# A change to a kernel

A Trainium2 kernel in raw Bass. Each change is traced through the code before it is run; then its result is given, and at the end why.

## The inputs

From the reference program:

~~~python
kernel_name = 'mk_macaron_d1_jaxref_r4_fe6fb5'
~~~

The reference program's inputs, by name, type and shape:

~~~text
L0_attn_u: float32 [2, 1024, 512]
L0_attn_W_in: float32 [2320, 512]
L0_attn_conv_w: float32 [1280, 1, 4]
L0_attn_conv_b: float32 [1280]
L0_attn_dt_bias: float32 [16]
L0_attn_A_log: float32 [16]
L0_attn_D: float32 [16]
L0_attn_norm_w: float32 [1024]
L0_attn_W_out: float32 [512, 1024]
L0_ffn_W_router: float32 [512, 8]
L0_ffn_We_gate: float32 [8, 512, 352]
L0_ffn_We_up: float32 [8, 512, 352]
L0_ffn_We_down: float32 [8, 352, 512]
L0_ffn_Ws_gate: float32 [512, 704]
L0_ffn_Ws_up: float32 [512, 704]
L0_ffn_Ws_down: float32 [704, 512]
~~~

## The kernel

This version passes the check below. Parts that the changes do not touch are left out, as marked.

~~~python
import concourse.bass as bass
from concourse import mybir
P = 128
D = 512
KD = D // P
TOK = 2048
NT = TOK // P
NB = 4
TB = NT // NB
BATCH = 2
BPB = NB // BATCH
TPB = NT // BATCH
NE = 8
FE = 352
NS = 2
NX = NE + NS
TOPK = 2
TS = 2 * P
NTL = (TOPK * TOK + NE * (TS - 1)) // TS
SJ = NS * NB // 2
JOBS = SJ + NTL + SJ
SETS = NS + NTL + NS
FCH = [(0, 128), (128, 128), (256, 96)]
NF = len(FCH)
HEADS = 16
HD = 64
DI = HEADS * HD
KI = DI // P
NCH = 10
TAPS = 4
WU = 256
NWU = 9
HG = 4
GH = HEADS // HG
EPS = 1e-5
ROUTE = 0.5
DECAY_FLOOR = -120.0
MASKED = -30000.0
HALVES = [(0, 0), (0, 1), (1, 0)]
LOG1P = [1.0 / (2 * k + 1) for k in range(1, 9)]
PLAN = ("ffn", "mixer", "ffn")
class Chain:
    def __init__(self, eng, sem):
        self.eng, self.sem, self.count, self.turn = eng, sem, 0, 0
    def mark(self, ins):
        ins.then_inc(self.sem, 1)
        self.count += 1
    def join(self):
        self.eng.wait_ge(self.sem, self.turn + self.count)
    def step(self, ins):
        self.mark(ins)
        self.join()
    def enter(self, i, per_turn):
        self.turn, self.start, self.per_turn = i * per_turn, self.count, per_turn
    def leave(self, turns):
        assert self.count - self.start == self.per_turn, self.count - self.start
        self.count += (turns - 1) * self.per_turn
        self.turn = 0
def program(nc, x, w_router, w_gate, w_up, w_down, w_in, w_dt, conv, heads, norm_w, w_out, out):
    routed_x = nc.dram_tensor("routed_x", (NTL * TS, D), mybir.dt.float32, kind="Internal").ap()
    routed_y = nc.dram_tensor("routed_y", (NTL * TS, D), mybir.dt.float32, kind="Internal").ap()
    F, R, B16, U32 = mybir.dt.float32, mybir.dt.float32r, mybir.dt.bfloat16, mybir.dt.uint32
    ACT, ALU, AX = mybir.ActivationFunctionType, mybir.AluOpType, mybir.AxisListType
    def sb(name, shape, dt=F):
        return nc.alloc_sbuf_tensor(name, shape, dt)
    def sem(name):
        return nc.alloc_semaphore(name)
    def each(ap, n):
        return ap.rearrange("p (a o) -> p a o", o=1).broadcast_to([P, ap.shape[1], n])
    def some(ap, n):
        return ap.rearrange("p (o a) -> p o a", o=1).broadcast_to([P, n, ap.shape[1]])
    X = sb("X", [P, NT, D])
# ... lines 73 to 106 left out
    arena = nc.sbuf_base
    def placer(start):
        at = [(start + 63) // 64 * 64]
        def place(name, shape, dt=F):
            size = {F: 4, R: 4, U32: 4, B16: 2}[dt]
            for n in shape[1:]:
                size *= n
            t = nc.alloc_sbuf_tensor_at(name, shape, dt, offset=at[0])
            at[0] += (size + 63) // 64 * 64
            return t
        return place
    ff = placer(arena)
    g_raw = ff("g_raw", [P, KD, FE])
    u_raw = ff("u_raw", [P, KD, FE])
# ... lines 121 to 126 left out
    xn = ff("xn", [P, NT, D])
    xs0 = ff("xs0", [P, 2, KD, D], R)
    xs1 = ff("xs1", [P, 2, KD, D], R)
    xs = [xs0, xs1]
    xn_at, xs0_at, xs1_at = (t[:].tensor.manual_sbuf_range[0] for t in (xn, xs0, xs1))
    r_a = ff("r_a", [P, NT, NE])
    r_b = ff("r_b", [P, NT, NE])
# ... lines 134 to 141 left out
    yg = nc.alloc_sbuf_tensor_at("yg", [P, 2, TOPK, D], F, offset=xn_at + 8 * D * 2)
    ys = nc.alloc_sbuf_tensor_at("ys", [P, 2, 2, D], F, offset=xs0_at)
    xgT = nc.alloc_sbuf_tensor_at("xgT", [P, 2, 2, KD, TS], R, offset=xs1_at)
    mx = placer(arena)
    NQ = TB * HEADS
    zs = mx("zs", [P, TB, DI])
# ... lines 148 to 150 left out
    L = mx("L", [P, HEADS, P])
    GB = mx("GB", [P, 2 * P])
# ... lines 153 to 159 left out
    d_e = mx("d_e", [P, NQ])
    d_z = mx("d_z", [P, NQ])
    d_q = mx("d_q", [P, NQ])
    d_p = mx("d_p", [P, NQ])
    dts = mx("dts", [P, NQ])
    d_a = mx("d_a", [P, NQ])
    ncs = mx("ncs", [P, NQ])
    w_raw = mx("w_raw", [P, 2, KD, WU])
    S = mx("S", [P, 2, DI])
    acc = mx("acc", [P, 2, D])
    xn_m = acc
    yT = mx("yT", [P, 2, KI, P], R)
    wdt_raw = mx("wdt_raw", [P, KD, HEADS])
    wdt = mx("wdt", [P, 2, KD, HEADS], R)
    halo = mx("halo", [P, NCH, TAPS - 1])
    ssq = mx("ssq", [P, 2])
    rs = mx("rs", [P, 2])
    aparts = mx("aparts", [P, 3, NQ], B16)
    ecs = mx("ecs", [P, NQ])
    dec = mx("dec", [P, NQ])
    wd = mx("wd", [P, NQ])
    mx_x = placer(xs0_at)
    xb = mx_x("xb", [P, 2, KD, D], R)
    w_hl = mx_x("w_hl", [P, 2, 2, KD, WU], R)
    pre = mx_x("pre", [P, 2, TAPS - 1 + D])
    place_of = lambda t: t[:].tensor.manual_sbuf_range
    assert place_of(zs)[1] <= place_of(d_raw)[1] and place_of(wo)[1] <= place_of(u_hl)[1]
    assert place_of(w_raw) == place_of(xg) and place_of(acc)[0] >= place_of(yg)[1]
    assert place_of(wdt_raw)[0] >= xn_at + 3 * TB * D * 4 and place_of(wd)[1] <= xs0_at
    assert place_of(g_raw)[1] <= place_of(zs)[0] + 2 * DI * 4 and place_of(u_raw)[1] <= place_of(zs)[0] + 3 * DI * 4
    assert place_of(xb) == place_of(xs0) and place_of(w_hl) == place_of(xs1)
    bank = [nc.alloc_psum_tensor(f"bank{i}", [P, 512], F) for i in range(8)]
    s_x = [sem(f"s_x{b}") for b in range(NB)]
    s_const = sem("s_const")
    c_pool = sem("c_pool")
    c_dve = sem("c_dve")
    c_act = sem("c_act")
    s_ready = sem("s_ready")
    READY = 6
    s_bf = sem("s_bf")
    s_out = sem("s_out")
    l_var = sem("l_var")
    l_rstd = sem("l_rstd")
    l_xn = sem("l_xn")
    l_tp = sem("l_tp")
    l_hi = sem("l_hi")
    l_lo = sem("l_lo")
    n_var = sem("n_var")
    n_rstd = sem("n_rstd")
    n_xn = sem("n_xn")
    n_tp = sem("n_tp")
    n_cp = sem("n_cp")
# ... lines 212 to 220 left out
    b_tp = sem("b_tp")
    b_hi = sem("b_hi")
    b_lo0 = sem("b_lo0")
    b_lo1 = sem("b_lo1")
    f_graw, f_uraw, f_draw = sem("f_graw"), sem("f_uraw"), sem("f_draw")
# ... lines 226 to 297 left out
    EVEN, ODD = (NTL + 1) // 2, NTL // 2
    LATE_BANKS = ((NTL * NF) % 2, 2 + (NTL * NF) % 2, 6, 7)
    SECOND = (0, 1, 1, 0)
    PAIRS = [range(t, t + 2) for t in range(TB, NT, 2)]
    def phase_counts(k):
        return PLAN[:k].count("ffn"), PLAN[:k].count("mixer")
    def wait_residual(eng, k):
        nf, nm = phase_counts(k)
        if k and PLAN[k - 1] == "ffn":
            eng.wait_ge(f_acc, nf * 2 * SJ * TB)
            eng.wait_ge(g_add, nf * TOPK * NT)
        elif k:
            eng.wait_ge(m_res, nm * NT)
    def loop_waits(eng, i):
        def after(s, n, each_turn, unit=1):
            if n <= 0:
                return
            eng.wait_ge(s, (i * each_turn + n) * unit)
        def settle(*sems):
            for s, each_turn in sems:
                eng.wait_ge(s, i * each_turn + each_turn)
        return after, settle
    block = nc.Block()
    with block:
        @block.sync
        def _(sp):
            def load_x(b):
                sp.dma_start(X[:, b * TB:(b + 1) * TB, :], x[:, b * TB:(b + 1) * TB, :]).then_inc(s_x[b], 16)
# ... lines 326 to 329 left out
            def ffn(k):
                nf, nm = phase_counts(k)
                g0 = nf * SETS
                def load_piece(piece, e):
                    ds = bass.ds(e, 1)
                    if piece == 0:
                        sp.dma_start(g_raw[:], w_gate[ds].rearrange("o p c n -> p (o c) n")).then_inc(f_graw, 16)
                    elif piece == 1:
                        sp.dma_start(u_raw[:], w_up[ds].rearrange("o p c n -> p (o c) n")).then_inc(f_uraw, 16)
                    else:
                        sp.dma_start(d_raw[:, 0:2, :], w_down[ds, 0:2 * P, :].rearrange("o (c p) n -> p (o c) n", p=P))\
                            .then_inc(f_draw, 16)
                        sp.dma_start(d_raw[0:FE - 2 * P, 2, :], w_down[ds, 2 * P:FE, :].rearrange("o p n -> p (o n)"))\
                            .then_inc(f_draw, 16)
                def load(e, g):
                    for piece in range(3):
                        sp.wait_ge(f_wlo, g * 3 - 2 + piece)
                        load_piece(piece, e)
                def rows(j, q):
                    sp.dma_start(xg[:, q], routed_x[bass.ds(j * TS, TS), :].rearrange("(a p) n -> p a n", p=P))\
                        .then_inc(t_xg[q], 16)
                for piece in range(3):
                    if k and piece < 2:
                        sp.wait_ge(m_yg, nm * NT - 2 + piece)
                    elif k:
                        wait_residual(sp, k)
# ... lines 356 to 399 left out
            for k, what in enumerate(PLAN):
                (ffn if what == "ffn" else mixer)(k)
            for b in range(NB):
                wait_residual(sp, len(PLAN))
                sp.dma_start(out[:, b * TB:(b + 1) * TB, :], X[:, b * TB:(b + 1) * TB, :]).then_inc(s_out, 16)
            sp.wait_ge(s_out, NB * 16)
        @block.gpsimd
        def _(pool):
# ... lines 408 to 431 left out
            pool.wait_ge(s_ready, READY)
            def rsqrt_ln(tiles, signal):
                n = tiles.stop - tiles.start
                own.step(pool.tensor_tensor(rstd[:, tiles], rstd[:, tiles], eps[:].broadcast_to([P, n]), ALU.add))
                pool.tensor_tensor(rstd[:, tiles], rstd[:, tiles], mhalf[:, 0:n], ALU.pow).then_inc(signal, 1)
            def ffn(k):
                nf, nm = phase_counts(k)
                g0 = nf * SETS
                def weights(piece, g, parity):
                    raw, hl = ((g_raw, g_hl), (u_raw, u_hl), (d_raw, d_hl))[piece]
                    pool.wait_ge(f_whi, g * 3 + (piece + 1))
                    if piece < 2:
                        pool.tensor_tensor(hl[:, parity, 1], raw[:], hl[:, parity, 0].bitcast(F), ALU.subtract)\
                            .then_inc(f_wlo, 1)
                    else:
                        fw = FE - 2 * P
                        pool.tensor_tensor(hl[:, parity, 1, 0:2], raw[:, 0:2], hl[:, parity, 0, 0:2].bitcast(F),
                                           ALU.subtract)
                        pool.tensor_tensor(hl[0:fw, parity, 1, 2], raw[0:fw, 2], hl[0:fw, parity, 0, 2].bitcast(F),
                                           ALU.subtract).then_inc(f_wlo, 1)
                for b in range(NB):
                    pool.wait_ge(n_var, nf * NB + b + 1)
                    rsqrt_ln(slice(b * TB, (b + 1) * TB), n_rstd)
                    if b < 3:
                        weights(b, g0, 0)
                for piece in range(3):
                    weights(piece, g0 + 1, 1)
                pool.wait_ge(n_slot, 2 * (nf + 1))
                pool.wait_ge(n_xn, (nf + 1) * NT)
                pool.wait_ge(d_zero, 16)
                for c in range(TOPK * NT):
                    pool.indirect_dma_start(routed_x, slot_rows(c), xn[:, c % NT], None).then_inc(d_sc, 16)
                for piece in range(3):
                    weights(piece, g0 + NS, 0)
                with pool.Fori(0, NTL // 2) as i:
                    for q in range(2):
                        for piece in range(3):
                            weights(piece, i * 2 + (g0 + NS + q + 1), (q + 1) % 2)
                for piece in range(3):
                    weights(piece, g0 + NS + NTL, 1)
                pool.wait_ge(t_st[0], (nf + 1) * EVEN * 16 + ST0)
                pool.wait_ge(t_st[1], (nf + 1) * ODD * 16 + ST0)
                pool.wait_ge(t_tp, (nf + 1) * NTL * 2)
                for t in range(NT):
# ... lines 476 to 483 left out
            def mixer(k):
                nf, _ = phase_counts(k)
                for q in range(TB):
                    pool.wait_ge(l_var, q + 1)
                    rsqrt_ln(slice(q, q + 1), l_rstd)
                pool.wait_ge(m_whi, 1)
                pool.tensor_tensor(w_hl[:, 0, 1], w_raw[:, 0], w_hl[:, 0, 0].bitcast(F), ALU.subtract).then_inc(m_wlo, 1)
                for piece in range(2):
                    pool.wait_ge(m_wo_hi, piece + 1)
# ... lines 493 to 495 left out
                def turn(i):
# ... lines 497 to 499 left out
                    def unit_lo(w):
                        after(m_whi, w + 1, BPB * NWU)
                        pool.tensor_tensor(w_hl[:, w % 2, 1], w_raw[:, w % 2], w_hl[:, w % 2, 0].bitcast(F),
                                           ALU.subtract).then_inc(m_wlo, 1)
                    def rms(n):
                        after(m_sq, n + 1, TPB)
                        it = slice(n % 2, n % 2 + 1)
                        own.step(pool.tensor_tensor(rs[:, it], ssq[:, it], by_di[:], ALU.mult))
                        own.step(pool.tensor_tensor(rs[:, it], rs[:, it], eps[:], ALU.add))
                        pool.tensor_tensor(rs[:, it], rs[:, it], mhalf[:, 0:1], ALU.pow).then_inc(m_rs, 1)
                    for j in range(BPB):
# ... lines 511 to 515 left out
                        for q in range(TB):
                            n = j * TB + q
                            hq = slice(q * HEADS, (q + 1) * HEADS)
                            pool.wait_ge(l_var, i * TPB + (n + TB + 1))
                            rsqrt_ln(slice(q, q + 1), l_rstd)
                            after(m_dec, j + 1, BPB)
                            after(m_C, n, TPB)
# ... lines 523 to 546 left out
            for k, what in enumerate(PLAN):
                (ffn if what == "ffn" else mixer)(k)
        @block.scalar
        def _(act):
# ... lines 551 to 553 left out
            def split_hi(dst, src, signal):
                act.activation(dst, src, ACT.Copy).then_inc(signal, 1)
            def norm_w_out(chunks):
                act.wait_ge(m_wo_raw, 16)
                for c in chunks:
                    w = zs[:, c // 2, c % 2 * D:(c % 2 + 1) * D]
                    act.activation(w, w, ACT.Copy, scale=nw[:, c:c + 1]).then_inc(m_wo_n, 1)
            def first_hi(q):
                act.wait_ge(l_tp, q + 1)
                split_hi(xb[:, 0, :, q * P:(q + 1) * P], bank[4 + q][:].rearrange("p (c t) -> p c t", c=KD), l_hi)
            def ffn(k):
                nf, nm = phase_counts(k)
                g0, j0 = nf * SETS, nf * JOBS
                mixer_next = PLAN[k + 1:k + 2] == ("mixer",)
                wait_residual(act, k)
                def weights(piece, g, parity):
                    raw, hl, arrived, n = ((g_raw, g_hl, f_graw, 16), (u_raw, u_hl, f_uraw, 16),
                                           (d_raw, d_hl, f_draw, 32))[piece]
                    act.wait_ge(arrived, (g + 1) * n)
                    if piece < 2:
                        split_hi(hl[:, parity, 0], raw[:], f_whi)
                    else:
                        act.activation(hl[:, parity, 0, 0:2], raw[:, 0:2], ACT.Copy)
                        split_hi(hl[0:FE - 2 * P, parity, 0, 2], raw[0:FE - 2 * P, 2], f_whi)
                def x_copy(t):
                    n = nf * NT + t
                    act.wait_ge(n_tp, n + 1)
                    if t >= 2:
                        act.wait_ge(n_lg, n - 1)
                    act.activation(tmpT[t % 2][:], bank[5 + t % 3][:], ACT.Copy).then_inc(n_cp, 1)
                    if t < 2 * TB:
                        split_hi(xs[t // TB][:, 0, :, t % TB * P:(t % TB + 1) * P],
                                 bank[5 + t % 3][:].rearrange("p (c t) -> p c t", c=KD), b_hi)
                def chunk(job, c, par, width, before):
                    fw = FCH[c][1]
                    v = job * NF + c
                    act.wait_ge(f_gu, v + 1)
                    act.wait_ge(f_hlo, v - 1 + LO0)
                    act.activation(gate[0:fw, par, 0:width], bank[par][0:fw, 0:width], ACT.Silu).then_inc(f_silu, 1)
                    act.wait_ge(f_h, v + 1 + H0)
                    if c == 0 and before:
                        act.wait_ge(*before)
                    split_hi(hT[0:fw, 0, c, 0:width], gate[0:fw, par, 0:width], f_hhi)
                def x_hi(t, bk):
                    act.wait_ge(b_tp, nf * 2 * TB + t - 2 * TB + 1)
                    split_hi(xs[(t // TB + 1) % 2][:, 0, :, t % TB * P:(t % TB + 1) * P],
                             bank[bk][:].rearrange("p (c t) -> p c t", c=KD), b_hi)
                def rows_hi(j, q, banks):
                    for a in range(2):
                        act.wait_ge(t_tp, (j + nf * NTL) * 2 + (a + 1))
                        split_hi(xgT[:, q, 0, :, a * P:(a + 1) * P],
                                 bank[banks[a]][:].rearrange("p (c t) -> p c t", c=KD), t_hi)
                def results(j, q, before):
                    for a in range(2):
                        act.wait_ge(t_dn, (j + nf * NTL) * 2 + (a + 1 + DN0))
                        if a == 0:
                            act.wait_ge(t_st[q], before * 16 + ST0)
                        act.activation(ys[:, q, a], bank[4 + a][:], ACT.Copy).then_inc(t_y, 1)
                    act.wait_ge(t_y, (j + nf * NTL + 1) * 2 + Y0)
                    act.dma_start(routed_y[bass.ds(j * TS, TS), :].rearrange("(a p) n -> p a n", p=P), ys[:, q])\
                        .then_inc(t_st[q], 16)
# ... lines 615 to 619 left out
                for job in range(SJ):
                    for c in range(NF):
# ... lines 622 to 625 left out
                        if job == 0 and c == NF - 1:
                            act.wait_ge(n_lg, (nf + 1) * NT)
                        chunk(j0 + job, c, (job * NF + c) % 2, D, (f_dn, (nf * 2 * SJ + job) * TB) if job else None)
                        if job == 0:
                            weights(c, g0 + 1, 1)
# ... lines 631 to 639 left out
                def tile(j, q, half, last):
                    job = j + (j0 + SJ)
                    for c in range(NF):
                        chunk(job, c, (q * NF + c) % 2, TS, (t_dn, (j + nf * NTL) * 2 + DN0))
                        if c == 0 and not last:
                            rows_hi(j + 1, (q + 1) % 2, (6, 7))
                        if c < 2:
                            weights(c + 1, j + (g0 + NS + 1), (q + 1) % 2)
                        else:
                            weights(0, j + (g0 + NS + 2), q)
                    if last:
# ... lines 651 to 657 left out
                for job in range(SJ):
                    v = (SJ + NTL + job) * NF
                    for c in range(NF):
                        chunk(j0 + SJ + NTL + job, c, (v + c) % 2, D,
                              (f_dn, ((nf * 2 + 1) * SJ + job) * TB) if job else (t_dn, (nf + 1) * NTL * 2 + DN0))
                        if job == 0 and c < 2:
                            weights(c + 1, g0 + NS + NTL + 1, 0)
# ... lines 665 to 667 left out
                        if job == SJ - 2 and mixer_next:
                            norm_w_out(range(c * NF, min((c + 1) * NF, KI)))
                    if job == 0:
                        act.wait_ge(t_st[0], (nf + 1) * EVEN * 16 + ST0)
# ... lines 672 to 674 left out
            def mixer(k):
                nf, nm = phase_counts(k)
                act.wait_ge(m_wo_n, KI)
                act.wait_ge(f_gu, nf * JOBS * NF)
                act.wait_ge(m_raw[0], 16)
                split_hi(w_hl[:, 0, 0], w_raw[:, 0], m_whi)
                for piece in range(4):
                    split_hi(wo[:, 0, 2 * piece:2 * piece + 2], zs[:, piece].rearrange("p (k n) -> p k n", k=2), m_wo_hi)
                def turn(i):
                    after, settle = loop_waits(act, i)
                    def unit_hi(w):
                        after(m_raw[w % 2], w // 2 + 1, BPB * NWU // 2, unit=16)
                        if w >= 2:
                            jj, u = divmod(w - 2, NWU)
                            if u < 5:
                                after(m_cp, jj * NCH + 2 * u + 2, BPB * NCH)
                            else:
                                after(m_zp, jj * 8 + (u - 5) * 2 + 2, 8 * BPB)
                        split_hi(w_hl[:, w % 2, 0], w_raw[:, w % 2], m_whi)
                    def conv_in(n, c):
                        b = bank[c % 2]
                        after(m_cp, n + 1, BPB * NCH)
                        after(m_conv, n - 1, BPB * NCH)
                        act.activation(pre[:, c % 2, TAPS - 1:], b[:], ACT.Copy).then_inc(m_pre, 1)
                        after(m_xc, n - 1, BPB * NCH)
                        act.activation(acc[:, c % 2], b[:], ACT.Identity, bias=cw[:, c, TAPS:TAPS + 1],
                                       scale=cw[:, c, TAPS - 1:TAPS]).then_inc(m_pre2, 1)
                    def conv_out(n, c):
                        after(m_conv, n + 1, BPB * NCH)
                        act.activation(xc[:, c], acc[:, c % 2], ACT.Silu).then_inc(m_xc, 1)
                    def y_hi(n):
                        for half in range(2):
                            after(m_F, 2 * n + half + 1, 2 * TPB)
                            after(m_out, n, TPB)
                            split_hi(yT[:, 0, 4 * half:4 * half + 4],
                                     bank[6 + half][:].rearrange("p (c t) -> p c t", c=4), m_yhi)
                    def squares(n):
                        after(m_yg, n + 1, TPB)
                        after(m_rs, n - 1, TPB)
                        after(m_sq, n, TPB)
                        act.activation(ysq[:], y[:, n % 2], ACT.Square, accum_out=ssq[:, n % 2:n % 2 + 1]).then_inc(m_sq, 1)
                    for j in range(BPB):
                        for u in range(NWU):
                            w = j * NWU + u
                            unit_hi(w + 1)
                            if u < 5:
# ... lines 721 to 730 left out
                                if u == 1:
                                    after(m_dtT, j + 1, BPB)
                                    after(m_yd, j * TB, TPB)
                                    act.activation(dtT, bank[3][0:HEADS, :], ACT.Copy).then_inc(m_dtc, 1)
                            else:
                                if u == 5:
                                    conv_out(j * NCH + NCH - 1, NCH - 1)
# ... lines 738 to 755 left out
                        for q in range(TB):
# ... lines 757 to 773 left out
                            act.wait_ge(l_tp, i * TPB + (n + TB + 1))
                            split_hi(xb[:, 0, :, q * P:(q + 1) * P], bank[3][:].rearrange("p (c t) -> p c t", c=KD), l_hi)
                    y_hi(TPB - 1)
                    squares(TPB - 1)
# ... lines 778 to 784 left out
            for k, what in enumerate(PLAN):
                (ffn if what == "ffn" else mixer)(k)
        @block.vector
        def _(dve):
            own = Chain(dve, c_dve)
            def ln_stats(tiles, places, signal):
                for xt, s in zip(tiles, places):
                    own.mark(dve.bn_stats(stats[:, s, :], xt))
                own.join()
                dve.tensor_copy(carrier[:], mhalf[:, 0:1])
                for s in places:
                    own.mark(dve.bn_aggr(mv[:, s, :], stats[:, s, :]))
                own.join()
                dve.tensor_copy(rstd[:, places[0]:places[-1] + 1],
                                mv[:, places[0]:places[-1] + 1, 1:2].rearrange("p t o -> p (t o)")).then_inc(signal, 1)
            def ln_scale(dst, xt, s):
                return dve.tensor_scalar(dst, xt, mv[:, s, 0:1], rstd[:, s:s + 1], ALU.subtract, ALU.mult)
            def lo_half(hl_lo, value, hl_hi, signal):
                dve.tensor_tensor(hl_lo, value, hl_hi.bitcast(F), ALU.subtract).then_inc(signal, 1)
            def ffn(k):
                nf, nm = phase_counts(k)
                j0 = nf * JOBS
                wait_residual(dve, k)
                def block_stats(b):
                    if k == 0:
                        dve.wait_ge(s_x[b], 16)
                    tiles = range(b * TB, (b + 1) * TB)
                    ln_stats([X[:, t, :] for t in tiles], tiles, n_var)
                def block_scale(b):
                    dve.wait_ge(n_rstd, nf * NB + b + 1)
                    for t in range(b * TB, (b + 1) * TB):
                        ln_scale(xn[:, t], X[:, t, :], t).then_inc(n_xn, 1)
                def x_lo_first(tiles):
                    for t in tiles:
                        b = t // TB
                        at = slice(t % TB * P, (t % TB + 1) * P)
                        dve.wait_ge(b_hi, nf * NT + t + 1)
                        lo_half(xs[b][:, 1, :, at], bank[5 + t % 3][:].rearrange("p (c t) -> p c t", c=KD),
                                xs[b][:, 0, :, at], b_lo0)
                def shift_logits():
                    logits = bank[4][:, 0:NT * NE].rearrange("p (t e) -> p t e", e=NE)
                    dve.wait_ge(n_lg, (nf + 1) * NT)
                    own.step(dve.tensor_reduce(r_1[:], logits, AX.X, ALU.max))
                    dve.tensor_tensor(r_a[:], logits, each(r_1[:], NE), ALU.subtract).then_inc(n_sh, 1)
                def choose():
                    dve.wait_ge(n_ex, nf + 1)
                    own.step(dve.tensor_reduce(r_1[:], r_b[:], AX.X, ALU.add))
                    own.step(dve.reciprocal(r_2[:], r_1[:]))
                    own.step(dve.tensor_tensor(r_a[:], r_b[:], each(r_2[:], NE), ALU.mult))
                    for t in range(NT):
                        own.mark(dve.max(r_top[:, t], r_a[:, t]))
                    own.join()
                    for t in range(NT):
                        own.mark(dve.max_index(r_idx[:, t], r_top[:, t], r_a[:, t]))
                    own.join()
                    for slot in range(TOPK):
                        own.mark(dve.tensor_scalar(r_val[:, slot], r_top[:, :, slot], ROUTE, None, ALU.mult))
                        own.mark(dve.tensor_copy(r_exp[:, slot], r_idx[:, :, slot]))
# ... lines 843 to 846 left out
                def place_rows():
# ... lines 848 to 869 left out
                    own.step(dve.tensor_reduce(r_te[:], r_cmp[:], AX.X, ALU.add))
                    own.step(dve.tensor_scalar(r_te[:], r_te[:], float(NE - 1), None, ALU.min))
                    dve.tensor_copy(tile_e[:], r_te[:]).then_inc(n_slot, 1)
                def chunk(job, c, par, width):
                    fw = FCH[c][1]
                    v = job * NF + c
                    dve.wait_ge(f_silu, v + 1)
                    dve.tensor_tensor(gate[0:fw, par, 0:width], gate[0:fw, par, 0:width], bank[2 + par][0:fw, 0:width],
                                      ALU.mult).then_inc(f_h, 1)
                    dve.wait_ge(f_hhi, v + 1)
                    lo_half(hT[0:fw, 1, c, 0:width], gate[0:fw, par, 0:width], hT[0:fw, 0, c, 0:width], f_hlo)
                n_acc, n_add = [nf * 2 * SJ * TB], [nf * TOPK * NT]
                def residual_written():
                    dve.wait_ge(f_acc, n_acc[0])
                    dve.wait_ge(g_add, n_add[0])
                def add_shared(b):
                    for a in range(TB):
                        t = b * TB + a
                        dve.wait_ge(f_dn, n_acc[0] + 1)
                        residual_written()
                        dve.scalar_tensor_tensor(X[:, t, :], bank[4 + a][:], ROUTE, X[:, t, :], ALU.mult, ALU.add)\
                            .then_inc(f_acc, 1)
                        n_acc[0] += 1
                def add_routed(t):
                    dve.wait_ge(g_y[t % 2], (nf * NT // 2 + t // 2 + 1) * TOPK * 16)
                    for slot in range(TOPK):
                        residual_written()
                        dve.scalar_tensor_tensor(X[:, t, :], yg[:, t % 2, slot], r_val[:, slot, t:t + 1], X[:, t, :],
                                                 ALU.mult, ALU.add).then_inc(g_add, 1)
                        n_add[0] += 1
                def x_lo(t, bk):
                    dve.wait_ge(b_hi, nf * NT + t + 1)
                    lo_half(xs[(t // TB + 1) % 2][:, 1, :, t % TB * P:(t % TB + 1) * P],
                            bank[bk][:].rearrange("p (c t) -> p c t", c=KD),
                            xs[(t // TB + 1) % 2][:, 0, :, t % TB * P:(t % TB + 1) * P], b_lo1)
                def first_lo(q):
                    dve.wait_ge(l_hi, q + 1)
                    lo_half(xb[:, 1, :, q * P:(q + 1) * P], bank[4 + q][:].rearrange("p (c t) -> p c t", c=KD),
                            xb[:, 0, :, q * P:(q + 1) * P], l_lo)
                def rows_lo(j, q, banks):
                    for a in range(2):
                        dve.wait_ge(t_hi, (j + nf * NTL) * 2 + (a + 1))
                        lo_half(xgT[:, q, 1, :, a * P:(a + 1) * P],
                                bank[banks[a]][:].rearrange("p (c t) -> p c t", c=KD),
                                xgT[:, q, 0, :, a * P:(a + 1) * P], t_lo)
                block_stats(0)
                block_scale(0)
                block_stats(1)
                x_lo_first(range(TB))
                block_scale(1)
                block_stats(2)
                block_scale(2)
                for job in range(SJ):
                    for c in range(NF):
                        if job == 0 and c == 0:
                            x_lo_first(range(TB, 2 * TB))
                        if job == 0 and c == NF - 1:
                            shift_logits()
                        chunk(j0 + job, c, (job * NF + c) % 2, D)
                        if job == 0 and c == 0:
                            block_stats(3)
                            block_scale(3)
                    if job == 0:
                        choose()
                        place_rows()
                    if job < SJ - 1:
                        add_shared(job % 2)
                par = (SJ * NF) % 2
                rows_lo(0, 0, (par, 2 + par))
                add_shared((SJ - 1) % 2)
                def tile(j, q, last):
                    job = j + (j0 + SJ)
                    for c in range(NF):
                        chunk(job, c, (q * NF + c) % 2, TS)
                        if c == 0 and not last:
                            rows_lo(j + 1, (q + 1) % 2, (6, 7))
                with dve.Fori(0, NTL // 2) as i:
# ... lines 947 to 951 left out
                for job in range(SJ):
                    v = (SJ + NTL + job) * NF
                    to_mixer = job == SJ - 1 and PLAN[k + 1:k + 2] == ("mixer",)
                    for c in range(NF):
                        chunk(j0 + SJ + NTL + job, c, (v + c) % 2, D)
                        if to_mixer and c >= 1:
                            first_lo(2 * c - 2)
                            first_lo(2 * c - 1)
                        for q in range(2 * c, 2 * c + 2) if to_mixer and c < 2 else ():
                            dve.wait_ge(l_rstd, q + 1)
                            if q >= 2:
                                dve.wait_ge(l_tp, q - 1)
                            ln_scale(xn_m[:, q % 2], X[:, q, :], q).then_inc(l_xn, 1)
                        first = (job * NF + c - 2) * 2
                        for t in range(max(first, 0), min(first + 2, NT)):
                            add_routed(t)
                        if PLAN[k + 1:k + 2] == ("mixer",) and (job, c) == (SJ - 2, NF - 1):
# ... lines 969 to 975 left out
            def mixer(k):
                nf, nm = phase_counts(k)
                wait_residual(dve, k)
                def turn(i):
                    after, settle = loop_waits(dve, i)
                    def heads_of(ap):
                        return ap.rearrange("p (h d) -> p h d", d=HD)
                    def y_lo(n):
                        for half in range(2):
                            after(m_yhi, 2 * n + half + 1, 2 * TPB)
                            lo_half(yT[:, 1, 4 * half:4 * half + 4],
                                    bank[6 + half][:].rearrange("p (c t) -> p c t", c=4),
                                    yT[:, 0, 4 * half:4 * half + 4], m_ylo)
                    def residual(n):
                        xt = X[:, bass.ds(i * TPB + n, 1), :].rearrange("p o n -> p (o n)")
                        after(m_out, n + 1, TPB)
                        after(m_rs, n + 1, TPB)
                        dve.scalar_tensor_tensor(xt, bank[2][:], rs[:, n % 2:n % 2 + 1], xt,
                                                 ALU.mult, ALU.add).then_inc(m_res, 1)
                    for j in range(BPB):
                        def conv(c):
                            n = j * NCH + c
                            after(m_pre2, n + 1, BPB * NCH)
                            own.mark(dve.tensor_copy(pre[:, c % 2, 0:TAPS - 1],
                                                     halo[:, c] if j else zero[:].broadcast_to([P, TAPS - 1])))
                            if j < BPB - 1:
                                own.mark(dve.tensor_copy(halo[:, c], pre[:, c % 2, D:D + TAPS - 1]))
# ... lines 1003 to 1009 left out
                        def softplus():
                            three = lambda t: t[:].rearrange("p (q h) -> p q h", h=HEADS)
                            after(m_dtp, j + 1, BPB)
                            own.step(dve.tensor_tensor(three(d_x), bank[2][:, 0:NQ].rearrange("p (q h) -> p q h", h=HEADS),
                                                       some(hp[:, 0:HEADS], TB), ALU.add))
                            own.step(dve.tensor_scalar(d_q[:], d_x[:], -1.0, None, ALU.mult))
                            dve.tensor_tensor(d_z[:], d_x[:], d_q[:], ALU.min).then_inc(m_dx, 1)
                        def log1p():
                            three = lambda t: t[:].rearrange("p (q h) -> p q h", h=HEADS)
# ... lines 1019 to 1048 left out
                        for q in range(TB):
                            n = j * TB + q
                            hq = slice(q * HEADS, (q + 1) * HEADS)
                            HB = HEADS // 2
                            nxt = i * TPB + (n + TB)
# ... lines 1054 to 1057 left out
                            for half in range(2):
                                hs = slice(half * DI // 2, (half + 1) * DI // 2)
                                after(m_xt, 2 * n + half + 1, 2 * TPB)
                                if half == 0:
# ... lines 1062 to 1072 left out
                            for half in range(2):
                                hs = slice(half * DI // 2, (half + 1) * DI // 2)
                                ins = dve.tensor_tensor(heads_of(xD[:, hs]), heads_of(bank[4 + half][:]),
                                                        each(hp[:, 2 * HEADS + half * HB:2 * HEADS + (half + 1) * HB], HD),
# ... lines 1077 to 1094 left out
                            for half in range(2):
                                hs = slice(half * DI // 2, (half + 1) * DI // 2)
                                ins = dve.tensor_tensor(heads_of(y[:, n % 2, hs]), heads_of(bank[6 + half][:]),
                                                        each(ecs[:, q * HEADS + half * HB:q * HEADS + (half + 1) * HB], HD),
# ... lines 1099 to 1102 left out
                            dve.wait_ge(l_hi, i * TPB + (n + TB + 1))
                            lo_half(xb[:, 1, :, q * P:(q + 1) * P], bank[3][:].rearrange("p (c t) -> p c t", c=KD),
                                    xb[:, 0, :, q * P:(q + 1) * P], l_lo)
                            after(m_D, n + 1, TPB)
                            after(m_Sd, n + 1, TPB)
# ... lines 1108 to 1137 left out
            for k, what in enumerate(PLAN):
                (ffn if what == "ffn" else mixer)(k)
        @block.tensor
        def _(pe):
            pe.wait_ge(s_ready, READY)
            pe.wait_ge(s_bf, 1)
            pe.wait_ge(s_const, 64)
            def ffn(k):
                nf, nm = phase_counts(k)
                g0, j0 = nf * SETS, nf * JOBS
                wait_residual(pe, k)
                def transpose(bk, src, signal):
                    for c in range(KD):
                        ins = pe.transpose(bank[bk][:, c * P:(c + 1) * P], src[:, c * P:(c + 1) * P], ident[:])
                    ins.then_inc(signal, 1)
                def logits(t):
                    pe.wait_ge(n_cp, nf * NT + t + 1)
                    for c in range(KD):
                        ins = pe.matmul(bank[4][:, t * NE:(t + 1) * NE], tmpT[t % 2][:, c * P:(c + 1) * P], wr[:, c],
                                        start=(c == 0), stop=(c == KD - 1))
                    ins.then_inc(n_lg, 1)
                def transpose_x(tiles):
                    for t in tiles:
                        pe.wait_ge(n_xn, nf * NT + t + 1)
                        if t >= 3:
                            pe.wait_ge(n_cp, nf * NT + t - 2)
                            pe.wait_ge(b_lo0, nf * 2 * TB + min(t - 2, 2 * TB))
                        transpose(5 + t % 3, xn[:, t], n_tp)
                def router(half):
                    for t in PAIRS[half]:
                        logits(t)
                    if half + 1 < len(PAIRS):
                        transpose_x(PAIRS[half + 1])
                def ranks():
                    pe.wait_ge(n_msk, nf + 1)
                    pe.wait_ge(f_h, j0 * NF + 2 + H0)
                    rank = bank[1][:, 0:NT * NE]
                    pe.matmul(rank, stri_b[:], r_sum[:].rearrange("p t e -> p (t e)"), start=True, stop=False)
                    for t in range(NT - 1):
                        pe.matmul(bank[1][:, (t + 1) * NE:NT * NE].rearrange("p (t e) -> p t e", e=NE), ones_b[:],
                                  some(r_sum[:, t], NT - 1 - t), start=False, stop=(t == NT - 2))
                    for t in range(NT):
                        ins = pe.matmul(bank[1][:, NT * NE:NT * NE + NE], ones_b[:], r_sum[:, t],
                                        start=(t == 0), stop=(t == NT - 1))
                    ins.then_inc(n_rank, 1)
                def gate_up(job, c, par, wpar, x_of, width, beside=None):
                    f0, fw = FCH[c]
                    v = job * NF + c
                    pe.wait_ge(f_h, v - 1 + H0)
                    for part, (w, dst) in enumerate(((g_hl, bank[par]), (u_hl, bank[2 + par]))):
                        n = 0
                        for kc in range(KD):
                            for hw, hx in HALVES:
                                ins = pe.matmul(dst[0:fw, 0:width], w[:, wpar, hw, kc, f0:f0 + fw], x_of(hx, kc),
                                                start=(n == 0), stop=(n == 3 * KD - 1))
                                n += 1
                        if part == 1:
                            ins.then_inc(f_gu, 1)
                        if beside:
                            beside(2 * c + part)
                def down(job, c, wpar, tiles, free, signal):
                    fw = FCH[c][1]
                    pe.wait_ge(f_hlo, job * NF + (c + 1) + LO0)
                    for a in range(tiles):
                        if c == 0:
                            free(a)
                        for m, (hh, hw) in enumerate(HALVES):
                            ins = pe.matmul(bank[4 + a][:], hT[0:fw, hh, c, a * P:(a + 1) * P], d_hl[0:fw, wpar, hw, c],
                                            start=(c == 0 and m == 0), stop=(c == NF - 1 and m == 2))
                        if c == NF - 1:
                            ins.then_inc(signal, 1)
                n_acc = nf * 2 * SJ * TB
                transpose_x(range(2))
                for t in range(TB):
                    logits(t)
                    if t + 2 < TB:
                        transpose_x(range(t + 2, t + 3))
                transpose_x(PAIRS[0])
                for job in range(SJ):
                    b, wpar = job % 2, job // 2
                    x_of = lambda h, kc: xs[b][:, h, kc]
                    if job == 1:
                        pe.wait_ge(n_rcp, nf + 1)
                    pe.wait_ge(b_lo0, nf * 2 * TB + (b + 1) * TB)
                    pe.wait_ge(f_wlo, (g0 + wpar) * 3 + 2)
                    for c in range(NF):
                        gate_up(j0 + job, c, (job * NF + c) % 2, wpar, x_of, D, beside=router if job == 0 else None)
                    if job == SJ - 1:
                        par = (SJ * NF) % 2
                        pe.wait_ge(t_xg[0], (nf * EVEN + 1) * 16)
                        pe.wait_ge(f_h, (j0 + job) * NF + 2 + H0)
                        transpose(par, xg[:, 0, 0], t_tp)
                        transpose(2 + par, xg[:, 0, 1], t_tp)
                    def free(a):
                        if job == 0 and a == 0:
                            pe.wait_ge(n_sh, nf + 1)
                            pe.wait_ge(n_cp, (nf + 1) * NT)
                        if job:
                            pe.wait_ge(f_acc, n_acc + (job - 1) * TB + a + 1)
                    pe.wait_ge(f_wlo, (g0 + wpar) * 3 + 3)
                    for c in range(NF):
                        down(j0 + job, c, wpar, TB, free, f_dn)
                        if job == 0 and c == NF - 1:
                            ranks()
                def tile(j, q, last):
# ... lines 1243 to 1246 left out
                    gate_up(job, 0, (q * NF) % 2, q, x_of, TS)
                    if not last:
                        if q == 0:
                            pe.wait_ge(t_xg[1], (i + (nf * ODD + 1)) * 16)
                        else:
                            pe.wait_ge(t_xg[0], (i + (nf * EVEN + 2)) * 16)
                        pe.wait_ge(t_lo, (j + (nf * NTL + 1)) * 2)
# ... lines 1254 to 1263 left out
                    def free(a):
                        pe.wait_ge(t_y, (j + nf * NTL - 1) * 2 + (a + 1 + Y0))
# ... lines 1266 to 1272 left out
                for job in range(SJ):
# ... lines 1274 to 1279 left out
                    def first_block(half):
                        for q in {3: (0, 1), 5: (2, 3)}.get(half, ()):
                            pe.wait_ge(l_xn, q + 1)
                            pe.wait_ge(f_acc, n_acc + (SJ + job - 1) * TB + q + 1)
                            transpose(4 + q, xn_m[:, q % 2], l_tp)
                    for c in range(NF):
                        gate_up(j0 + SJ + NTL + job, c, (v + c) % 2, wpar, x_of, D, beside=first_block if to_mixer else None)
                    if job == 0:
                        pe.wait_ge(f_h, (j0 + SJ + NTL) * NF + 2 + H0)
                        for a in range(2):
                            transpose((v + 1) % 2 + 2 * a, xn[:, 3 * TB + a], b_tp)
                    def free(a):
                        if to_mixer:
                            pe.wait_ge(l_lo, a + 1)
                        elif job:
                            pe.wait_ge(f_acc, n_acc + (SJ + job - 1) * TB + a + 1)
                        elif a < 2:
                            pe.wait_ge(t_y, (nf + 1) * NTL * 2 + Y0)
                        else:
                            pe.wait_ge(b_lo1, nf * 2 * TB + TB)
                    pe.wait_ge(f_wlo, (g0 + NS + NTL + job // 2) * 3 + 3)
# ... lines 1301 to 1306 left out
            def mixer(k):
                def turn(i):
                    after, settle = loop_waits(pe, i)
                    def y_features(n):
                        after(m_yg, n + 1, TPB)
                        for half in range(2):
                            for c in range(4):
                                ins = pe.transpose(bank[6 + half][:, c * P:(c + 1) * P],
                                                   y[:, n % 2, (4 * half + c) * P:(4 * half + c + 1) * P], ident[:])
                            ins.then_inc(m_F, 1)
# ... lines 1317 to 1331 left out
                    for j in range(BPB):
                        pe.wait_ge(l_lo, i * TPB + (j + 1) * TB)
                        for u in range(NWU):
                            w = j * NWU + u
                            after(m_wlo, w + 1, BPB * NWU)
                            wt = w_hl[:, w % 2]
                            if u < 5:
                                for c in (2 * u, 2 * u + 1):
                                    n = j * NCH + c
                                    if c < 2:
                                        after(m_L, HG * j * TB, HG * TPB)
                                        after(m_pre2, j * NCH, BPB * NCH)
                                    else:
                                        after(m_pre2, n - 1, BPB * NCH)
                                    m = 0
# ... lines 1347 to 1408 left out
                        for q in range(TB):
# ... lines 1410 to 1416 left out
                            after(m_dtc, j + 1, BPB)
                            pe.wait_ge(l_lo, i * TPB + (n + TB))
                            pe.matmul(bank[3][:, 0:P], xc[:, 0, tt], xc[:, 1, tt], start=True, stop=True)
                            pe.transpose(bank[3][:, P:2 * P], xc[:, 0, tt], ident[:]).then_inc(m_G, 1)
# ... lines 1421 to 1471 left out
    def by_rows(w, rows=P):
        k = w.shape[-2] // rows
        return np.moveaxis(w.reshape(*w.shape[:-2], k, rows, w.shape[-1]), -3, -2)
    def experts(routed, shared):
        half = shared.shape[1] // NS
        return np.concatenate([routed, shared.reshape(D, NS, half).transpose(1, 0, 2)])
# ... lines 1478 to 1498 left out
def kernel(**inputs):
# ... lines 1500 to 1504 left out
    for name, a in arrange(inputs).items():
        a = np.ascontiguousarray(a)
        arrays[f"in_{name}"] = a
        args.append(nc.dram_tensor(f"in_{name}", a.shape, mybir.dt.from_np(a.dtype), kind="ExternalInput").ap())
    out = nc.dram_tensor("out", (P, NT, D), mybir.dt.float32, kind="ExternalOutput").ap()
# ... lines 1510 to 1513 left out
~~~

## The check

Each version is built for the chip and then run in the instruction-level simulator with its race detector on. The run must end, and the outputs must be finite and agree with the reference within bounds. A version can fail by a data race, a semaphore race, a deadlock, NaN or inf, wrong values, a read of memory that it has not written, or a refusal by the build. The simulator fills memory that was never written with NaN and refuses most reads of bytes that still belong to an earlier tile.

## Change 1, to the kernel above

~~~diff
--- before.py
+++ after.py
@@ -450,8 +450,9 @@
                         pool.tensor_tensor(hl[0:fw, parity, 1, 2], raw[0:fw, 2], hl[0:fw, parity, 0, 2].bitcast(F),
                                            ALU.subtract).then_inc(f_wlo, 1)
                 for b in range(NB):
-                    pool.wait_ge(n_var, nf * NB + b + 1)
-                    rsqrt_ln(slice(b * TB, (b + 1) * TB), n_rstd)
+                    if b or not nm:
+                        pool.wait_ge(n_var, nf * NB + b + 1 - nm)
+                        rsqrt_ln(slice(b * TB, (b + 1) * TB), n_rstd)
                     if b < 3:
                         weights(b, g0, 0)
                 for piece in range(3):
@@ -581,7 +582,7 @@
                     if t >= 2:
                         act.wait_ge(n_lg, n - 1)
                     act.activation(tmpT[t % 2][:], bank[5 + t % 3][:], ACT.Copy).then_inc(n_cp, 1)
-                    if t < 2 * TB:
+                    if nm * TB <= t < 2 * TB:
                         split_hi(xs[t // TB][:, 0, :, t % TB * P:(t % TB + 1) * P],
                                  bank[5 + t % 3][:].rearrange("p (c t) -> p c t", c=KD), b_hi)
                 def chunk(job, c, par, width, before):
@@ -811,14 +812,15 @@
                     tiles = range(b * TB, (b + 1) * TB)
                     ln_stats([X[:, t, :] for t in tiles], tiles, n_var)
                 def block_scale(b):
-                    dve.wait_ge(n_rstd, nf * NB + b + 1)
+                    if b or not nm:
+                        dve.wait_ge(n_rstd, nf * NB + b + 1 - nm)
                     for t in range(b * TB, (b + 1) * TB):
                         ln_scale(xn[:, t], X[:, t, :], t).then_inc(n_xn, 1)
                 def x_lo_first(tiles):
                     for t in tiles:
                         b = t // TB
                         at = slice(t % TB * P, (t % TB + 1) * P)
-                        dve.wait_ge(b_hi, nf * NT + t + 1)
+                        dve.wait_ge(b_hi, nf * NT + t + 1 - nm * TB)
                         lo_half(xs[b][:, 1, :, at], bank[5 + t % 3][:].rearrange("p (c t) -> p c t", c=KD),
                                 xs[b][:, 0, :, at], b_lo0)
                 def shift_logits():
@@ -898,7 +900,7 @@
                                                  ALU.mult, ALU.add).then_inc(g_add, 1)
                         n_add[0] += 1
                 def x_lo(t, bk):
-                    dve.wait_ge(b_hi, nf * NT + t + 1)
+                    dve.wait_ge(b_hi, nf * NT + t + 1 - nm * TB)
                     lo_half(xs[(t // TB + 1) % 2][:, 1, :, t % TB * P:(t % TB + 1) * P],
                             bank[bk][:].rearrange("p (c t) -> p c t", c=KD),
                             xs[(t // TB + 1) % 2][:, 0, :, t % TB * P:(t % TB + 1) * P], b_lo1)
@@ -912,10 +914,12 @@
                         lo_half(xgT[:, q, 1, :, a * P:(a + 1) * P],
                                 bank[banks[a]][:].rearrange("p (c t) -> p c t", c=KD),
                                 xgT[:, q, 0, :, a * P:(a + 1) * P], t_lo)
-                block_stats(0)
+                if not nm:
+                    block_stats(0)
                 block_scale(0)
                 block_stats(1)
-                x_lo_first(range(TB))
+                if not nm:
+                    x_lo_first(range(TB))
                 block_scale(1)
                 block_stats(2)
                 block_scale(2)
@@ -1161,7 +1165,7 @@
                         pe.wait_ge(n_xn, nf * NT + t + 1)
                         if t >= 3:
                             pe.wait_ge(n_cp, nf * NT + t - 2)
-                            pe.wait_ge(b_lo0, nf * 2 * TB + min(t - 2, 2 * TB))
+                            pe.wait_ge(b_lo0, nf * 2 * TB - nm * TB + min(t - 2, 2 * TB))
                         transpose(5 + t % 3, xn[:, t], n_tp)
                 def router(half):
                     for t in PAIRS[half]:
@@ -1218,7 +1222,10 @@
                     x_of = lambda h, kc: xs[b][:, h, kc]
                     if job == 1:
                         pe.wait_ge(n_rcp, nf + 1)
-                    pe.wait_ge(b_lo0, nf * 2 * TB + (b + 1) * TB)
+                    if nm and b == 0:
+                        pe.wait_ge(l_lo, TB + nm * NT)
+                    else:
+                        pe.wait_ge(b_lo0, nf * 2 * TB - nm * TB + (b + 1) * TB)
                     pe.wait_ge(f_wlo, (g0 + wpar) * 3 + 2)
                     for c in range(NF):
                         gate_up(j0 + job, c, (job * NF + c) % 2, wpar, x_of, D, beside=router if job == 0 else None)
~~~

### Trace

1. Hunks in order.
   - Pool `ffn`: for b=0 with nm=1 the `n_var` wait and `rsqrt_ln` go. Later targets drop by nm. Touches rstd[0:4], `n_var`, `n_rstd`.
   - `x_copy`: `split_hi` into xs only for `nm * TB <= t < 2 * TB`. Touches xs0, banks 5..7, `b_hi`.
   - `block_scale`: wait skipped for b=0 with nm=1, otherwise target less nm.
   - `x_lo_first`, `x_lo`: `b_hi` targets less nm*TB.
   - Vector start: `block_stats(0)` and `x_lo_first(range(TB))` only when nm=0.
   - Tensor `transpose_x`: `b_lo0` target less nm*TB.
   - Tensor job loop: for b=0 with nm=1 the wait is `l_lo >= TB + nm * NT`, otherwise `b_lo0` shifted.

2. Which calls change? PLAN is ffn, mixer, ffn, so k=0 has (nf, nm)=(0,0) and is identical. k=2 has (1,1). Only k=2 needs tracing.

3. `n_var` and `n_rstd`. k=0 leaves each at 4. In k=2, blocks 1, 2, 3 raise them to 5, 6, 7. Pool waits for `nf * NB + b + 1 - nm` = 5, 6, 7, and the vector engine waits for the same on `n_rstd`. Each target equals the increment of its own block, so no early pass and no missing count. Pool's `own` count is tracked as instructions are emitted, so the dropped step moves the count and its joins together.

4. `b_hi`. k=0 gives 8 from `x_copy` and 8 from `x_hi`, total 16. In k=2, `x_copy` gives one each for t=4..7 (17..20) and `x_hi` one each for t=8..15 (21..28). `x_lo_first` for t=4 waits 16+5-4=17, for t=7 waits 20. `x_lo` for t=8 waits 21, for t=15 waits 28. All exact.

5. `b_lo0`. k=0 leaves 8; k=2 adds 4. `transpose_x` waits 8-4+min(t-2,8): t=3 gives 5 and t=6 gives 8, both already met. Is bank 5+t%3 then overwritten too soon? Its previous occupant for t=6 is tile 3, which has no hi or lo split now; its only reader is the `tmpT` copy, covered by `n_cp >= nf * NT + t - 2` = 20, the fourth copy of this call. For t=7 the target is 9, the lo of tile 4 in the same bank 6. For t=10 and later it is 12, the final value. Gate/up of odd blocks waits 8-4+8=12. No target exceeds 12, and the bank reuse closes on `n_cp` and `b_lo0`.

6. `l_lo`. `first_lo` in k=0 supplies 4. The mixer's inner loop issues one `l_lo` per q: BATCH turns of TPB=8, 16 in all. Total 20 = `TB + nm * NT`. The mixer's tensor side waits only to `i * TPB + (n + TB)` = 19; with the total of 20 the new wait for 20 is reachable and really covers the last lo write. Even jobs 0 and 2 both use it.

7. What do the bytes in xs0 hold then? The mixer writes `xb[:, 0, :, q * P:...]` and `xb[:, 1, ...]`, and an assert says `place_of(xb) == place_of(xs0)`. Shapes agree, [P,2,KD,D] float32r, and the column position q*P matches t%TB*P. The last four fills come in turn 1, j=1, n=4..7, with `nxt = i * TPB + (n + TB)` = 16..19. X has 16 tiles, so these cannot be used unmapped as X indices. The mapping lies in lines 1054 to 1057, left out. The printed counts show that the lookahead runs there: Pool waits `l_var` to 20, scalar waits `l_tp` to 20, vector waits `l_hi` to 20. A cyclic mapping gives tiles 0..3, which is block 0 of the next ffn; a clamp would give other tiles. The printed lines do not decide it, and no printed line contradicts the cyclic reading.

8. Under that reading, are X tiles 0..3 final at that point? Their mixer residuals belong to turn 0 and are issued by the vector engine, which also computes the statistics, a full turn earlier. No other mixer line shown writes X. The values are what ffn block 0 would normalise.

9. mv and rstd slots 0..3. Pool's lookahead uses `rsqrt_ln(slice(q, q + 1), l_rstd)`, the same slots that `ln_scale(xn[:, t], X[:, t, :], t)` now reads for t=0..3. After the fourth fill no shown line rewrites them; `block_stats(1)` touches slots 4..7. The lookahead's scaled tile reaches the tensor transpose and then `l_hi`, which the vector engine waits to 20, so the rstd writes are behind the new reads.

10. Dropping `n_rstd` for block 0 also drops a wait on Pool. xn[0:4] is 8192 bytes. `w_raw` equals xg, also 8192 bytes, and S at 8192, acc and yT follow with the asserts on `yg` and `wdt_raw`; xg at the start of xn fits these. Can the vector write land on w_raw while Pool still reads it in `unit_lo`? Pool issues `rms(n)` for each tile, and the vector residual waits `after(m_rs, n + 1, TPB)`, 16 by the end. The Trainium skill says each Pool core takes an instruction only after its share of the one before, so a core's partition share is read before its later `rms` result. `wait_residual(dve, k)` demands `m_res >= 16`. The exact placement of the last `unit_lo` is left out; units precede the q loop in the other engines' printed order. No race is visible.

11. The same removal lets Pool begin `weights(0, g0, 0)` before vector statistics. Its lo write into g_hl waits `f_whi`, and the scalar engine increments that in this call only after `wait_residual(act, k)`. The order behind mixer readers survives through `m_res`.

12. xs1 shares bytes with `w_hl`. Scalar first writes it at t=4, after `n_tp`, after `n_xn` of block 1, after `n_rstd` of block 1, which Pool issues after its mixer work. Closed as before. For xs0 the scalar now writes nothing until the late `x_hi`; no competing writer precedes job 0, and ys comes later.

13. Progress. Tensor transposes tiles 0..3 once `n_xn` rises, with the logits unchanged; tiles 4 and 5 need block 1, whose statistics follow `block_scale(0)` directly. Tile 7 waits for the lo of tile 4, issued at vector job 0, c=0, after `block_scale(2)`; Pool serves block 2 without any job 0 result. No cycle.

14. Forecast: every count lands exactly on its final value, and the removed waits are replaced by `m_res`, `l_hi` and `l_lo`. The riskiest new access is gate/up of job 0 reading xs0 filled by the mixer; `pe.wait_ge(l_lo, TB + nm * NT)` orders it, while its content rests on the unseen mapping of `nxt`. If that mapping were not cyclic, finite wrong values would follow. A pass is the likelier result.

Verdict before the run: it passes the check (chance of passing: 80 in 100).

### Result

The version read memory that it had not written, or went out of bounds.

~~~text
RuntimeError: Attempt to read data for sbuf tensor xs0_58 (id: 50) accessed memory that's potentially conflicting with
  - xb_104 (line 114, 
~~~

## Trying a fix

The message refuses a read through `xs0` because the bytes conflict with `xb`; the text is cut after `line 114`. In the second `ffn` call, `nm` is 1, so `x_copy` no longer writes `xs0` for `t` below 4 and `x_lo_first(range(TB))` is skipped. The mixer's `first_lo`, `split_hi` and `lo_half` writes filled those bytes under the name `xb`. Yet `x_of` still hands `gate_up` `xs[b]`, which is `xs0` for jobs 0 and 2. Equal placement gives equal addresses, while the simulator also follows which tensor owns the bytes. The repair must read that block by its writer's name, with no copy. Changing `x_of` covers both jobs. Late `x_hi` and `x_lo` write `xs0` themselves, so later reads of it need no change.

~~~diff
--- before.py
+++ after.py
@@ -1220,5 +1220,6 @@
                 for job in range(SJ):
                     b, wpar = job % 2, job // 2
-                    x_of = lambda h, kc: xs[b][:, h, kc]
+                    x_now = xb if nm and b == 0 else xs[b]
+                    x_of = lambda h, kc: x_now[:, h, kc]
                     if job == 1:
                         pe.wait_ge(n_rcp, nf + 1)
~~~

`xb` and `xs0` have one shape, dtype and address range, so the matmuls read the same bytes under the name that wrote them, after `l_lo` reaches 20. No count or space total changes. The left risks are the unseen mapping of `nxt`, which likely wraps to tiles 0 to 3, and a race hidden by the early stop, such as the new `xn` write over `w_raw`. A pass is the likelier outcome. Chance of passing: 80 in 100.

The patched version passed the check.

The run confirms that reading block 0 as `xb` satisfies the check, though the patched version was not run on a chip. It quiets the ownership check: the matmuls read the same bytes under the same `l_lo` wait, and the change is kept whole. `first_lo` is not the mixer's: it stands in `ffn`. Nor must the read use the writer's name: a rewrite through `xs0` would serve, but undo the saving. The lines that use `nxt` are left out, but the pass, with outputs that agree with the reference, bears out that the last four fills hold tiles 0 to 3.

## Why change 1 failed

The deciding rule, from the check, is that most reads of bytes last written under one tensor, these matmul reads among them, are refused when made under another that overlaps it. A wait orders such a read but does not change the owner.

Before the change, `x_copy` and `x_lo_first(range(TB))` rewrote the block through `xs[0]` before job 0 read it. By the code, a chip would read the same bytes under either name, so only the checker objects.

The trace in hindsight. Step 7 went wrong. It took the assert `place_of(xb) == place_of(xs0)`, with equal shape and dtype, as enough, and went on to test only content. It did not ask whether the read uses the name under which the bytes were written, though the check states that most reads of bytes still belonging to an earlier tile are refused.

Step 12 came close: it noted that the scalar engine now writes nothing to xs0 until the late `x_hi`, yet asked only about competing writers. Step 14 named the right access, but treated `l_lo` as closing all of it except the mapping of `nxt`.

The deciding counts in steps 3 to 6 hold: 5 to 7 for `n_var` and `n_rstd`, 17 to 28 for `b_hi`, 5 to 12 for `b_lo0`, and 20 for `l_lo`. The patched version passed with them unchanged.

To carry over. When a change deletes the rewrite of a buffer and lets a later phase read what an earlier phase left at the same address, check that the writer and the reader use the same tensor. Equal address, shape and dtype, with a correct wait, do not satisfy this checker for most reads.
